# A change to a kernel

A Trainium2 kernel in raw Bass. Each change is traced through the code before it is run; then its result is given, and at the end why.

## The inputs

From the reference program:

~~~python
kernel_name = 'mk_prb_d1_jaxref_r8_9cd6d6'
~~~

The reference program's inputs, by name, type and shape:

~~~text
L0_attn_x: float32 [32, 256, 128]
L0_attn_W_x: float32 [256, 128]
L0_attn_b_x: float32 [256]
L0_attn_W_g: float32 [256, 128]
L0_attn_b_g: float32 [256]
L0_attn_conv_w: float32 [256, 1, 3]
L0_attn_conv_b: float32 [256]
L0_attn_A_raw: float32 [256, 16]
L0_attn_B_ssm: float32 [256, 16]
L0_attn_C_ssm: float32 [256, 16]
L0_attn_W_dt: float32 [256, 128]
L0_attn_b_dt: float32 [256]
L0_attn_W_out: float32 [128, 256]
L0_attn_b_out: float32 [128]
L0_attn_ln_g: float32 [128]
L0_attn_ln_b: float32 [128]
L0_ffn_W1: float32 [8, 128, 512]
L0_ffn_b1: float32 [8, 512]
L0_ffn_W2: float32 [8, 512, 128]
L0_ffn_b2: float32 [8, 128]
~~~

## The kernel

This version passes the check below. Parts that the changes do not touch are left out, as marked.

~~~python
from contextlib import ExitStack
import concourse.bass as bass
from concourse import mybir
ALU = mybir.AluOpType
ACT = mybir.ActivationFunctionType
AX_X = mybir.AxisListType.X
F32 = mybir.dt.float32
F32R = mybir.dt.float32r
BF16 = mybir.dt.bfloat16
I32 = mybir.dt.int32
U32 = mybir.dt.uint32
P = 128
Q = 32
NQ = P // Q
FT = 256
EPS = 1e-5
SOFT = 20.0
DT_MIN, DT_MAX = 0.001, 2.0
def ssm_moe_layer(nc, x, W_x, b_x, W_g, b_g, conv_w, conv_b, A_raw, B_ssm, C_ssm, W_dt, b_dt,
                  W_out, b_out, ln_g, ln_b, W1, b1, W2, b2, out):
    B, L, D = x.shape
    H, S = A_raw.shape
    E, _, DFF = W1.shape
    assert D == P and H % P == 0 and DFF % P == 0 and L % P == 0
    NTOK = B * L
    NT = NTOK // P
    HB = H // P
    KB = DFF // P
    NC = L // Q
    BC = B * NC
    CH = 512
    NCH = NTOK // CH
    TPC = CH // P
    NG = P // NQ
    NPAIR = HB * NG // 2
    PPB = NG // 2
    MAXT = (NTOK + E * (FT - 1)) // FT
    ROWS = (MAXT + 2) * FT
    QT = 4
    TQ = NT // QT
    NACT = 11
    GB = 4
    NGATE = B // GB
    FH = FT // P
    NPM = 6
    AVF = 3
    NYP = 8
    with ExitStack() as ctx:
        def sb(name, shape, dt=F32):
            return ctx.enter_context(nc.sbuf_tensor(name, shape, dt))
        def sem(name):
            return ctx.enter_context(nc.semaphore(name))
        xs_dram = nc.dram_tensor("sorted_tokens", [ROWS, D], F32).ap()
        ys_dram = nc.dram_tensor("sorted_outputs", [ROWS, D], F32).ap()
        RA = sb("RA", [P, NTOK])
        RB = sb("RB", [P, HB, NTOK])
        RC = sb("RC", [P, HB, NTOK])
        XN = RA[:, :].rearrange("p (t d) -> p t d", d=D)
        UT = [RA[:, :].rearrange("p (g c) -> p g c", g=NG), RC[:, 0, :].rearrange("p (g c) -> p g c", g=NG)]
        YT = [RC[:, 1, :], RA[:, :]]
        INTRA = RB[:, 0, :].rearrange("p (g m) -> p g m", m=P)
        NGRP = HB * NG
        INJ = RB[:, 1, 0:NGRP * NQ * S].rearrange("p (g m) -> p g m", m=NQ * S)
        READ = RB[:, 1, NGRP * NQ * S:NGRP * NQ * S + NPAIR * P].rearrange("p (r m) -> p r m", m=P)
        RR = sb("RR", [P, 7 * CH], F32R)
        xh = [RR[:, s * CH:(s + 1) * CH] for s in range(2)]
        xl = [RR[:, (2 + s) * CH:(3 + s) * CH] for s in range(2)]
        PW = RR[:, 4 * CH:4 * CH + 2 * 3 * HB * P].rearrange("p (v j m) -> p v j m", v=2, m=P)
        W1h = [RR[:, o * DFF:(o + 1) * DFF] for o in (0, 1, 4)]
        W1l = [RR[:, o * DFF:(o + 1) * DFF] for o in (2, 3, 5)]
        XT = RR[:, 6 * DFF:6 * DFF + 2 * FT]
        XTF = sb("XTF", [P, FT])
        AR = sb("AR", [P, 11 * CH])
        xin = [AR[:, s * CH:(s + 1) * CH].rearrange("p (t d) -> p t d", d=D) for s in range(2)]
        mb = [AR[:, (2 + s) * CH:(3 + s) * CH] for s in range(2)]
        eb = [AR[:, (4 + s) * CH:(5 + s) * CH] for s in range(2)]
        junk = AR[:, 6 * CH:7 * CH]
        W2S = [AR[:, s * DFF:(s + 1) * DFF].rearrange("p (k d) -> p k d", k=KB) for s in range(3)]
        W1RAW = [AR[:, 3 * CH:4 * CH], AR[:, 9 * CH:10 * CH], AR[:, 10 * CH:11 * CH]]
        def raw_slot(k):
            return k + 1 if k < 2 else 0 if k == 2 else k % 3
        def raw_loads(k):
            return sum(raw_slot(j) == raw_slot(k) for j in range(k + 1))
        HID = [AR[:, (4 + 2 * n) * CH:(6 + 2 * n) * CH].rearrange("p (k t) -> p k t", k=KB) for n in range(2)]
        XSIN = AR[:, 8 * CH:8 * CH + FT].rearrange("p (h d) -> p h d", h=FH)
        YSB = AR[:, 8 * CH + FT:9 * CH].rearrange("p (h d) -> p h d", h=FH)
        TG = AR[:, 9 * CH:11 * CH]
        identity = sb("identity", [P, P])
        vrows = sb("vrows", [8 + E * KB, P])
        VC = sb("VC", [P, 8 + E * KB])
        bx, bg, bdt, cb = (VC[:, 2 * n:2 * n + 2] for n in range(4))
        B1C = VC[:, 8:8 + E * KB].rearrange("p (e k) -> p e k", e=E)
        cw = sb("cw", [P, HB, 3])
# ... lines 94 to 127 left out
        FST = [sb(f"FST{k}", [P, 8, 6]) for k in range(2)]
        fs = [[sb(f"fs{n}_{k}", [P, 8]) for n in range(5)] for k in range(3)]
        o = [0]
        def carve(region, n, dt=F32):
            a = region[:, o[0]:o[0] + n]
            o[0] += n
            return a if dt == F32 else a.bitcast(dt)
        RC1 = RC[:, 1, :]
        ZERO = carve(RC1, 10 * D)
        ST = carve(RC1, NT * 6).rearrange("p (t k) -> p t k", k=6)
        lt = [carve(RC1, NT) for _ in range(12)]
        ti = carve(RC1, NT, I32)
        OH = carve(RC1, E * NT // 2, BF16)
        PI = carve(RC1, E * NT)
        PA = carve(RC1, E * NT)
        ONE = carve(RC1, E * NT)
        ULT = carve(RC1, P // 2, BF16)
        ONEB = carve(RC1, P // 2, BF16)
# ... lines 146 to 149 left out
        WRAW = carve(RC1, (3 * HB + HB) * D).rearrange("p (j d) -> p j d", d=D)
        NS2 = HB * S * (Q + 1)
        o[0] = 0
        EX = carve(RC1, NS2).rearrange("p (b s j) -> p b s j", b=HB, s=S)
        ER = carve(RC1, HB * S * Q).rearrange("p (b s j) -> p b s j", b=HB, s=S)
        KP = carve(RC1, HB * (2 * Q - 1)).rearrange("p (b j) -> p b j", b=HB)
        TA = carve(RC1, HB * (Q + 1) * Q)
        TB = carve(RC1, HB * (Q + 1) * Q)
        D0 = [AR[:, n * BC:(n + 1) * BC] for n in range(2)]
        SX = [AR[:, (2 + n) * BC:(3 + n) * BC] for n in range(2)]
        TB8 = 8
        NB8 = NT // TB8
        TC = TB8 * D
        def batch(region, k):
            return region[:, k * TC:(k + 1) * TC].rearrange("p (t d) -> p t d", d=D)
        NAR = NB8 // 2
        GA = [batch(AR[:, 2 * CH:], n) for n in range(NAR)] + [batch(RB[:, 0, 0:NTOK // 2], n) for n in range(NB8 - NAR)]
        TH = NTOK // 4
        VV = [batch(RB[:, 1, o4:], k) for o4 in (0, 2 * TH, TH, 3 * TH) for k in range(2)]
        assert NB8 == 8 and NG * P == NTOK // 2 and NG * NQ * S == NTOK // 4 and PPB * P == NTOK // 4
        PS = ctx.enter_context(nc.psum_tensor("PS", [P, 8, 512], F32))
        ps = [PS[:, n, :] for n in range(8)]
        lng_b = lng[:, :].rearrange("p (o d) -> p o d", o=1).broadcast_to([P, TB8, D])
        def vpsum(n, t):
            return ps[(2 * n + t // 4) % 8][:, (t % 4) * D:(t % 4 + 1) * D]
        s_x = [sem(f"x_loaded_{q}") for q in range(QT)]
        s_small = sem("small_loaded")
        s_wraw = sem("weights_loaded")
        s_const = sem("pool_constants")
        s_dve = sem("vector_chain")
        s_act = sem("scalar_chain")
        s_lnv = sem("variance_ready")
        s_lny = sem("rstd_estimate_ready")
        s_nmr = sem("scales_ready")
        s_nrm = sem("xn_quarter_ready_vector")
        s_nra = sem("xn_quarter_ready_scalar")
        s_wsh = sem("w1_high_ready")
        s_step = sem("pool_steps")
        s_step2 = sem("vector_steps")
        s_fg = sem("last_scaled")
        s_fp = sem("last_part_normalised_vector")
        s_actl = sem("last_log_ready")
        s_wt = sem("weights_transposed")
        s_wh = sem("weights_high_ready")
        s_wl = sem("weights_low_ready")
        s_vt = sem("vectors_transposed")
        s_vc = sem("vectors_ready")
        s_zero = sem("zero_tile_ready")
        s_fill = sem("sorted_tokens_cleared")
        s_oh = sem("one_hot_ready")
# ... lines 200 to 206 left out
        s_lo = [sem(f"chunk_low_ready_{s}") for s in range(2)]
        s_pr = [[sem(f"projected_{n}_{hb}") for hb in range(HB)] for n in ("dt", "u", "g")]
        s_min = [sem(f"clamped_ready_{hb}") for hb in range(HB)]
        s_dte = [sem(f"dt_bank_read_{hb}") for hb in range(HB)]
        s_ue = [sem(f"u_stored_{hb}") for hb in range(HB)]
        s_ge = [sem(f"z_stored_{hb}") for hb in range(HB)]
        s_exp = [sem(f"exp_ready_{hb}") for hb in range(HB)]
        s_ln = [sem(f"softplus_summed_{hb}") for hb in range(HB)]
        s_sig = sem("gate_piece_ready")
        s_asp = sem("a_softplus_input")
        s_asq = sem("a_softplus_done")
        s_earg = sem("exponents_ready")
        s_eexp = sem("decays_ready")
        s_jv = sem("iotas_ready")
        s_mat = sem("matrices_ready")
        s_w1 = [sem(f"w1_loaded_{s}") for s in range(3)]
        s_w2 = [sem(f"w2_loaded_{s}") for s in range(3)]
        s_ws = sem("w1_split")
        s_b2 = sem("b2_pair_ready")
        s_xs = sem("sorted_tile_loaded")
        s_tt = sem("sorted_tile_transposed")
        s_xtr = sem("sorted_tile_in_place")
        s_xlo = sem("sorted_tile_low_ready")
        s_m1 = [sem(f"expert_{n}_hidden") for n in "ab"]
        s_re = [sem(f"expert_{n}_relu") for n in "ab"]
        s_m2 = sem("expert_output_summed")
        s_ysb = sem("expert_output_in_sbuf")
        s_yad = sem("expert_bias_added")
# ... lines 235 to 258 left out
        ZR = 10
        XSR = ROWS // P
        NZ = -(-XSR // ZR)
        YR = (ROWS - NTOK) // P
# ... lines 263 to 273 left out
        NSMALL = len(small)
        def gate_cols(n):
            return slice(n * GB * L, (n + 1) * GB * L)
        def expert_bounds(eng):
            eng.wait_ge(s_bnd, 1)
            return [0] + [eng.value_load(tsi[0:1, e:e + 1], min_val=e, max_val=MAXT) for e in range(1, E + 1)]
        block = ctx.enter_context(nc.Block())
        @block.sync
        def _(sp):
            sp.sem_inc(s_yst, 16)
            for q in range(QT):
                sp.dma_start(XN[:, q * TQ:(q + 1) * TQ, :], x_v[:, q * TQ:(q + 1) * TQ, :]).then_inc(s_x[q], 16)
            for dst, src in small:
                sp.dma_start(dst, src, allow_slow_non_contiguous=True).then_inc(s_small, 16)
            sp.wait_ge(s_zero, 1)
            for n in range(NZ):
# ... lines 290 to 294 left out
            for k in range(2):
                sp.dma_start(W1RAW[raw_slot(k)], W1[k]).then_inc(s_w1[raw_slot(k)], 16)
            sp.wait_ge(s_nrm, 1)
            sp.wait_ge(s_nra, 1)
# ... lines 299 to 302 left out
            with sp.Fori(1, NCH // 2) as i:
                for s in range(2):
                    sp.wait_ge(s_xt[s], i)
                    sp.dma_start(xin[s], XN[:, bass.ds((i * 2 + s) * TPC, TPC), :]).then_inc(s_xin[s], 16)
            def load_w1(k):
                sp.dma_start(W1RAW[raw_slot(k)], W1[k % E]).then_inc(s_w1[raw_slot(k)], 16)
            def load_w2(k):
                sp.dma_start(W2S[k % 3], W2[k % E].rearrange("(k p) d -> p k d", p=P)).then_inc(s_w2[k % 3], 16)
                sp.dma_start(b2s[:, k % 3, :], b2[k % E:k % E + 1, :].broadcast_to([P, D])).then_inc(s_w2[k % 3], 16)
            bounds = expert_bounds(sp)
            sp.wait_ge(s_scat, 16 * NT)
            sp.dma_start(XSIN, xs_v[0]).then_inc(s_xs, 16)
            for s in range(2):
                sp.wait_ge(s_xt[s], NCH // 2)
                load_w2(s)
            sp.wait_ge(s_tt, 1)
            sp.dma_start(XSIN, xs_v[1]).then_inc(s_xs, 16)
            for hb in range(HB):
                sp.wait_ge(s_exp[hb], NCH)
                sp.wait_ge(s_dte[hb], NCH)
            load_w1(2)
            load_w2(2)
            w1_before = {1: [3], 2: [4, 5], 3: [6], 4: [7], 5: [8]}
            for g in range(E):
                if 1 <= g < E - 1:
                    sp.wait_ge(s_m2, bounds[g])
                    load_w2(g + 2)
                for k in w1_before.get(g, []):
                    if k == 4:
                        sp.wait_ge(s_earg, 1)
                    if k == 3 or k >= 6:
                        sp.wait_ge(s_ws, k if k == 3 else k - 2)
                    load_w1(k)
                with sp.Fori(bounds[g], bounds[g + 1]) as i:
                    sp.wait_ge(s_tt, i + 2)
                    sp.dma_start(XSIN, xs_v[bass.ds(i + 2, 1)].rearrange("o p h d -> p (o h) d")).then_inc(s_xs, 16)
                    sp.wait_ge(s_yad, i + 1)
                    sp.dma_start(ys_v[bass.ds(i, 1)].rearrange("o p h d -> p (o h) d"), YSB).then_inc(s_yst, 16)
            for n in range(NB8):
                if n % (NB8 // 2) == 0:
                    sp.wait_ge(s_yps, PPB if n == 0 else NPAIR)
                sp.dma_start(VV[n], x_v[:, n * TB8:(n + 1) * TB8, :]).then_inc(s_xr[n], 16)
            for n in range(NB8):
                if n == NB8 - 1:
                    sp.wait_ge(s_flast, 1)
                else:
                    sp.wait_ge(s_fo, n + 1)
                sp.dma_start(out_v[:, n * TB8:(n + 1) * TB8, :], VV[n]).then_inc(s_out, 16)
            sp.wait_ge(s_out, 16 * NB8)
        @block.gpsimd
        def _(pool):
            nc.gpsimd.memset(ZERO, 0.0).then_inc(s_zero, 1)
            nc.gpsimd.iota(jv[:, :], [[1, Q + 1]], base=0, channel_multiplier=0,
                           allow_small_or_imprecise_dtypes=True).then_inc(s_jv, 1)
            nc.gpsimd.iota(jr[:, :], [[-1, Q]], base=Q - 1, channel_multiplier=0,
                           allow_small_or_imprecise_dtypes=True).then_inc(s_jv, 1)
            nc.gpsimd.memset(identity[:, :], 0.0).then_inc(s_const, 1)
            nc.gpsimd.memset(ULT, 1.0).then_inc(s_const, 1)
            nc.gpsimd.memset(cmask[:, :], 1.0).then_inc(s_const, 1)
            pool.wait_ge(s_const, 3)
            nc.gpsimd.affine_select(out=identity[:, :], in_=identity[:, :], compare_op=ALU.not_equal, fill=1.0, base=0,
                                    pattern=[[-1, P]], channel_multiplier=1).then_inc(s_const, 1)
            nc.gpsimd.affine_select(out=ULT, in_=ULT, compare_op=ALU.is_gt, fill=0.0, base=0,
                                    pattern=[[1, P]], channel_multiplier=-1).then_inc(s_const, 1)
            nc.gpsimd.affine_select(out=cmask[:, :].rearrange("p (b c) -> p b c", c=NC),
                                    in_=cmask[:, :].rearrange("p (b c) -> p b c", c=NC), compare_op=ALU.is_gt,
                                    fill=0.0, base=0, pattern=[[0, B], [1, NC]], channel_multiplier=0).then_inc(s_const, 1)
            for q in range(QT):
                pool.wait_ge(s_nmr, q + 1)
                for t in range(q * TQ, (q + 1) * TQ - NACT):
                    ins = nc.gpsimd.tensor_scalar(XN[:, t, :], XN[:, t, :], mean[:, t:t + 1], rstd[:, t:t + 1],
                                                  ALU.subtract, ALU.mult)
                ins.then_inc(s_nrm, 1)
            pool.wait_ge(s_nrm, QT)
            pool.wait_ge(s_nra, QT)
            pool.wait_ge(s_pos, 1)
            pool.wait_ge(s_fill, 16 * (NZ + 2))
            for t in range(NT):
                nc.gpsimd.indirect_dma_start(out=xs_dram, out_offset=bass.IndirectOffsetOnAxis(ap=posi[:, t:t + 1], axis=0),
                                             in_=XN[:, t, :], in_offset=None).then_inc(s_scat, 16)
            def low_part(i):
                pool.wait_ge(s_xtr, i + 1)
                nc.gpsimd.tensor_tensor(XT[:, FT:2 * FT], XTF[:, :], XT[:, 0:FT].bitcast(F32), ALU.subtract
                                        ).then_inc(s_xlo, 1)
            bounds = expert_bounds(pool)
            low_part(0)
            for g in range(E):
                pool.wait_ge(s_w2[g % 3], 32 * (g // 3 + 1))
                pool.wait_ge(s_w2[(g + 1) % 3], 32 * ((g + 1) // 3 + 1))
                if g >= 1:
                    pool.wait_ge(s_yad, bounds[g])
                nc.gpsimd.tensor_tensor(b2p[:, :], b2s[:, g % 3, :], b2s[:, (g + 1) % 3, :], ALU.add).then_inc(s_b2, 1)
                pool.wait_ge(s_b2, 3 * g + 1)
                nc.gpsimd.tensor_scalar(b2p[:, :], b2p[:, :], 0.5, 0.0, ALU.mult, ALU.add).then_inc(s_b2, 1)
                pool.wait_ge(s_b2, 3 * g + 2)
                pool.wait_ge(s_small, 16 * NSMALL)
                nc.gpsimd.tensor_tensor(b2p[:, :], b2p[:, :], lnb[:, :], ALU.add).then_inc(s_b2, 1)
                pool.wait_ge(s_b2, 3 * g + 3)
                with pool.Fori(bounds[g], bounds[g + 1]) as i:
                    low_part(i + 1)
                    pool.wait_ge(s_ysb, i + 2)
                    nc.gpsimd.tensor_tensor(YSB, YSB, b2p[:, :].rearrange("p (o d) -> p o d", o=1).broadcast_to([P, FH, D]),
                                            ALU.add).then_inc(s_yad, 1)
            def gather(n):
                for t in range(TB8):
                    nc.gpsimd.indirect_dma_start(out=GA[n][:, t, :], out_offset=None, in_=ys_dram,
                                                 in_offset=bass.IndirectOffsetOnAxis(
                                                     ap=posi[:, n * TB8 + t:n * TB8 + t + 1], axis=0)).then_inc(s_gat[n], 16)
            def base(n):
                pool.wait_ge(s_gat[n], 16 * TB8)
                pool.wait_ge(s_xr[n], 16)
                nc.gpsimd.tensor_tensor(GA[n], GA[n], VV[n], ALU.add).then_inc(s_base, 1)
            pool.wait_ge(s_yst, bounds[E] * 16 + 16)
            pool.wait_ge(s_m2, bounds[E])
            pool.wait_ge(s_xs, bounds[E] * 16 + 32)
            pool.sem_inc(s_step, 1)
            pool.wait_ge(s_mat, 1)
            for n in range(NAR):
                gather(n)
            pool.wait_ge(s_yps, PPB)
            for n in range(NAR, NB8):
                gather(n)
# ... lines 425 to 427 left out
            for n in range(NAR, NB8):
                base(n)
            pool.wait_ge(s_base, NB8)
            for n in range(NB8 - 1):
                if n < NPM:
                    pool.wait_ge(s_fn, n + 1)
                    if n >= AVF:
                        pool.wait_ge(s_fp, n - AVF + 1)
                    nc.gpsimd.tensor_tensor(VV[n], VV[n], lng_b, ALU.mult).then_inc(s_fg, 1)
                pool.wait_ge(s_fg, n + 1)
                nc.gpsimd.tensor_tensor(VV[n], VV[n], GA[n], ALU.add).then_inc(s_fo, 1)
        @block.scalar
        def _(act):
            act.sem_inc(s_ysb, 1)
            nc.scalar.preload_act_table_set("natural_log_exp_and_others")
            act.dma_start(WRAW[:, 0:HB, :], W_dt.rearrange("(b p) d -> p b d", p=P)).then_inc(s_wraw, 16)
# ... lines 444 to 446 left out
            def quarter(q):
                act.wait_ge(s_lnv, q + 1)
                c = slice(q * TQ, (q + 1) * TQ)
                nc.scalar.activation(lt[5][:, c], lt[4][:, c], ACT.Ln).then_inc(s_act, 1)
                act.wait_ge(s_act, q + 1)
                nc.scalar.activation(lt[6][:, c], lt[5][:, c], ACT.Exp, scale=-0.5).then_inc(s_lny, 1)
            def normalise(q):
                act.wait_ge(s_nmr, q + 1)
                for t in range((q + 1) * TQ - NACT, (q + 1) * TQ):
                    ins = nc.scalar.activation(XN[:, t, :], XN[:, t, :], ACT.Identity, scale=rstd[:, t:t + 1],
                                               bias=nmr[:, t:t + 1])
                ins.then_inc(s_nra, 1)
# ... lines 459 to 466 left out
            def high(s, i):
                act.wait_ge(s_xt[s], i + 1)
                if not isinstance(i, int) or i:
                    act.wait_ge(s_pr[2][HB - 1], i * 2 + (s - 1))
                nc.scalar.activation(xh[s], ps[s], ACT.Copy).then_inc(s_hi[s], 1)
            def gate_input(c, odd):
                if odd:
                    act.wait_ge(s_pr[1][HB - 1], c + 1)
                    nc.scalar.activation(RB[:, HB - 1, bass.ds(c * CH, CH)], ps[4 + HB - 1], ACT.Identity,
                                         bias=bx[:, HB - 1:HB]).then_inc(s_ue[HB - 1], 1)
                for hb in range(HB):
                    act.wait_ge(s_pr[2][hb], c + 1)
                    nc.scalar.activation(RC[:, hb, bass.ds(c * CH, CH)], ps[6 + hb], ACT.Identity,
                                         bias=bg[:, hb:hb + 1]).then_inc(s_ge[hb], 1)
            def softplus(c, blocks=range(HB)):
                for hb in blocks:
                    act.wait_ge(s_min[hb], c + 1)
                    nc.scalar.activation(eb[hb], mb[hb], ACT.Exp).then_inc(s_exp[hb], 1)
                    act.wait_ge(s_exp[hb], c + 1)
                    nc.scalar.activation(eb[hb], eb[hb], ACT.Ln, bias=1.0, accum_out=acc1[:, hb, bass.ds(c, 1)]
                                         ).then_inc(s_ln[hb], 1)
# ... lines 488 to 493 left out
            act.wait_ge(s_vc, 1)
            bounds = expert_bounds(act)
            act.wait_ge(s_pos, 1)
            act.wait_ge(s_fill, 16 * (NZ + 2))
            softplus(0)
            high(0, 1)
            gate_input(0, False)
            softplus(1)
            with act.Fori(1, NCH // 2 - 1) as i:
                for s in range(2):
                    high(1 - s, i + s)
                    gate_input(i * 2 + (s - 1), s == 0)
                    softplus(i * 2 + s)
            high(1, NCH // 2 - 1)
            gate_input(NCH - 3, True)
            softplus(NCH - 2)
            gate_input(NCH - 2, False)
            def high_weights(k):
                act.wait_ge(s_w1[raw_slot(k)], 16)
                nc.scalar.activation(W1h[k], W1RAW[raw_slot(k)], ACT.Copy).then_inc(s_wsh, 1)
            high_weights(0)
            softplus(NCH - 1, [0])
            act.wait_ge(s_tt, 1)
            nc.scalar.activation(XTF[:, :], ps[0][:, 0:FT], ACT.Copy)
            act.wait_ge(s_pr[2][HB - 1], NCH)
            nc.scalar.activation(XT[:, 0:FT], ps[0][:, 0:FT], ACT.Copy).then_inc(s_xtr, 1)
            high_weights(1)
            gate_input(NCH - 1, True)
            softplus(NCH - 1, [1])
            nc.scalar.preload_act_table_set("sigmoid_and_others")
            NPIECE = HB * NGATE
            RCF = RC[:, :, :].rearrange("p b t -> p (b t)")
            def gate_piece(n):
                z = RCF[:, bass.ds(n * (GB * L), GB * L)]
                nc.scalar.activation(z, z, ACT.Sigmoid, scale=-1.0).then_inc(s_sig, 1)
            def place_tile(i):
                act.wait_ge(s_tt, i + 1)
                act.wait_ge(s_xlo, i)
                nc.scalar.activation(XTF[:, :], ps[4][:, 0:FT], ACT.Copy)
                nc.scalar.activation(XT[:, 0:FT], ps[4][:, 0:FT], ACT.Copy).then_inc(s_xtr, 1)
            for hb in range(HB):
# ... lines 535 to 537 left out
            for g in range(E):
                if g == 2:
                    with act.If(bounds[2] < NPIECE):
                        with act.Fori(bounds[2], NPIECE) as n:
                            gate_piece(n)
                    nc.scalar.preload_act_table_set("natural_log_exp_and_others")
                    act.wait_ge(s_earg, 1)
                    nc.scalar.activation(EX, EX, ACT.Exp)
                    nc.scalar.activation(ER, ER, ACT.Exp).then_inc(s_eexp, 1)
                with act.Fori(bounds[g], bounds[g + 1]) as i:
                    for n in range(2):
                        e = (g + n) % E
# ... lines 550 to 555 left out
                    if g < 2:
                        with act.If(i < NPIECE):
                            gate_piece(nc.s_assert_within(i, 0, NPIECE - 1, skip_runtime_bounds_check_because="the If"))
                    act.wait_ge(s_m2, i + 1)
                    act.wait_ge(s_yst, i * 16 + 16)
                    for h in range(FH):
                        ins = nc.scalar.activation(YSB[:, h, :], ps[5 + h][:, 0:D], ACT.Copy, scale=0.5)
                    ins.then_inc(s_ysb, 1)
            def again(n):
                act.wait_ge(s_base, n + 1)
                for t in range(TB8):
                    ti_ = n * TB8 + t
                    ins = nc.scalar.activation(VV[n][:, t, :], VV[n][:, t, :], ACT.Identity, scale=rstd[:, ti_:ti_ + 1],
                                               bias=nmr[:, ti_:ti_ + 1])
                ins.then_inc(s_xa, 1)
            AHEAD = 4
# ... lines 572 to 580 left out
            def apply(n):
                f = fs[n % 3]
                act.wait_ge(s_fr, n + 1)
                for t in range(TB8 if n < AVF else TB8 // 2):
                    ins = nc.scalar.activation(VV[n][:, t, :], vpsum(n, t), ACT.Identity,
                                               scale=f[3][:, t:t + 1], bias=f[4][:, t:t + 1])
                ins.then_inc(s_fn, 1)
# ... lines 588 to 599 left out
        def _(dve):
            count = [0]
            def link(ins):
                count[0] += 1
                ins.then_inc(s_dve, 1)
                dve.wait_ge(s_dve, count[0])
            V = nc.vector
# ... lines 607 to 613 left out
            def refine(v, y, a, b_):
                link(V.tensor_tensor(a, y, y, ALU.mult))
                link(V.tensor_tensor(b_, a, v, ALU.mult))
                link(V.tensor_scalar(a, b_, -0.5, 1.5, ALU.mult, ALU.add))
                link(V.tensor_tensor(y, y, a, ALU.mult))
            def variance(st, m, v, t1, t2):
                V.tensor_tensor(m, st[:, :, 1], st[:, :, 4], ALU.add)
                V.tensor_tensor(t1, st[:, :, 1], st[:, :, 4], ALU.subtract)
                link(V.tensor_tensor(v, st[:, :, 2], st[:, :, 5], ALU.add))
                link(V.scalar_tensor_tensor(t2, t1, 0.25, t1, ALU.mult, ALU.mult))
                V.tensor_scalar(m, m, 0.5, None, ALU.mult)
                link(V.scalar_tensor_tensor(t1, v, 1.0 / D, t2, ALU.mult, ALU.add))
            xd = lt[9][:, 0:2 * TQ].rearrange("p (t k) -> p t k", k=2)
            def statistics(q):
                c = slice(q * TQ, (q + 1) * TQ)
                dve.wait_ge(s_x[q], 16)
                for t in range(q * TQ, (q + 1) * TQ):
                    ins = V.bn_stats(ST[:, t, :], XN[:, t, :])
                link(ins)
                variance(ST[:, c, :], mean[:, c], lt[3][:, c], lt[1][:, c], lt[2][:, c])
                V.tensor_scalar(lt[4][:, c], lt[1][:, c], EPS, None, ALU.add).then_inc(s_lnv, 1)
            def scales(q):
                c = slice(q * TQ, (q + 1) * TQ)
                dve.wait_ge(s_lny, q + 1)
                link(V.tensor_copy(rstd[:, c], lt[6][:, c]))
                refine(lt[4][:, c], rstd[:, c], lt[7][:, c], lt[8][:, c])
                link(V.tensor_tensor(xd, XN[:, c, 0:2], mean[:, c].rearrange("p (t o) -> p t o", o=1).broadcast_to([P, TQ, 2]),
                                     ALU.subtract))
                V.scalar_tensor_tensor(nmr[:, c], mean[:, c], -1.0, rstd[:, c], ALU.mult, ALU.mult).then_inc(s_nmr, 1)
                link(V.tensor_tensor(xd, xd, rstd[:, c].rearrange("p (t o) -> p t o", o=1).broadcast_to([P, TQ, 2]),
                                     ALU.mult))
                link(V.tensor_tensor(lt[0][:, c], xd[:, :, 0], xd[:, :, 1], ALU.add))
# ... lines 646 to 667 left out
            def low(s, i):
                dve.wait_ge(s_hi[s], i + 1)
                V.tensor_tensor(xl[s], ps[s], xh[s].bitcast(F32), ALU.subtract).then_inc(s_lo[s], 1)
            dve.wait_ge(s_wh, 3 * HB)
            for n in range(3 * HB):
# ... lines 673 to 708 left out
            def clamp(c, hb):
                dve.wait_ge(s_pr[0][hb], c + 1)
                if not isinstance(c, int) or c:
                    dve.wait_ge(s_exp[hb], c)
                V.tensor_scalar(mb[hb], ps[2 + hb], bdt[:, hb:hb + 1], SOFT, ALU.add, ALU.min).then_inc(s_min[hb], 1)
                dve.wait_ge(s_min[hb], c + 1)
                V.scalar_tensor_tensor(junk, ps[2 + hb], bdt[:, hb:hb + 1], mb[hb], ALU.add, ALU.subtract,
                                       accum_out=acc2[:, hb, bass.ds(c, 1)]).then_inc(s_dte[hb], 1)
            def split_low(k):
                dve.wait_ge(s_wsh, k + 1)
                V.tensor_tensor(W1l[k % 3], W1RAW[raw_slot(k)], W1h[k % 3].bitcast(F32), ALU.subtract).then_inc(s_ws, 1)
            def step(s, i, last=False):
                c = i * 2 + s
                clamp(c, 0)
                if not last:
                    low(1 - s, i + s)
                clamp(c, 1)
                if last:
                    split_low(0)
                for hb in range(HB - s):
                    dve.wait_ge(s_pr[1][hb], c + 1)
                    V.tensor_scalar(RB[:, hb, bass.ds(c * CH, CH)], ps[4 + hb], bx[:, hb:hb + 1], None, ALU.add
                                    ).then_inc(s_ue[hb], 1)
            step(0, 0)
# ... lines 733 to 736 left out
            step(0, NCH // 2 - 1)
            step(1, NCH // 2 - 1, last=True)
            split_low(1)
            bounds = expert_bounds(dve)
            for hb in range(HB):
                dve.wait_ge(s_dte[hb], NCH)
                dve.wait_ge(s_ln[hb], NCH)
                dve.wait_ge(s_ue[hb], NCH)
            V.tensor_reduce(dtv[:, :, 0], acc1[:, :, :], AX_X, ALU.add)
            link(V.tensor_reduce(dtv[:, :, 1], acc2[:, :, :], AX_X, ALU.add))
            link(V.tensor_tensor(dtv[:, :, 0], dtv[:, :, 0], dtv[:, :, 1], ALU.add))
            link(V.tensor_scalar(dtv[:, :, 0], dtv[:, :, 0], 1.0 / NTOK, DT_MIN, ALU.mult, ALU.max))
            link(V.tensor_scalar(dtv[:, :, 0], dtv[:, :, 0], DT_MAX, None, ALU.min))
            dve.wait_ge(s_asq, 2)
            link(V.tensor_tensor(Aneg[:, :, :], sv[:, :, :], sv2[:, :, :], ALU.add))
            link(V.tensor_scalar(Aneg[:, :, :], Aneg[:, :, :], -1.0, None, ALU.mult))
            for hb in range(HB):
                link(V.tensor_scalar(aval[:, hb, :], Aneg[:, hb, :], dtv[:, hb, 0:1], None, ALU.mult))
            def split_weights(k):
                dve.wait_ge(s_w1[raw_slot(k)], 16 * raw_loads(k))
                if k >= 3:
                    dve.wait_ge(s_m2, bounds[k - 2])
                dve.sem_inc(s_step2, 1)
                V.tensor_copy(W1h[k % 3], W1RAW[raw_slot(k)]).then_inc(s_wsh, 1)
                split_low(k)
            dve.wait_ge(s_ws, 2)
            for hb in range(HB):
                for n in range(NGATE):
                    c = gate_cols(n)
                    u, z = RB[:, hb, c], RC[:, hb, c]
                    u3 = u.rearrange("p (b l) -> p b l", l=L)
                    t3 = TG.rearrange("p (b l) -> p b l", l=L)
                    link(V.tensor_scalar(TG, u, cwn[:, hb, 1:2], cbn[:, hb:hb + 1], ALU.mult, ALU.add))
                    link(V.scalar_tensor_tensor(t3[:, :, 1:L], u3[:, :, 0:L - 1], cwn[:, hb, 0:1], t3[:, :, 1:L],
                                                ALU.mult, ALU.add))
# ... lines 772 to 774 left out
                    link(V.tensor_tensor(TG, TG, z, ALU.mult))
                    link(V.tensor_tensor(z, u, TG, ALU.subtract))
                    if hb == 0 and n == 0:
                        dve.wait_ge(s_scat, 16 * NT)
                        dve.wait_ge(s_xin[0], 16 * NCH // 2)
                        dve.wait_ge(s_xin[1], 16 * NCH // 2)
                    w = GB * NC
                    link(V.transpose(UT[hb][:, :, n * w:(n + 1) * w].rearrange("p g c -> p c g"),
                                     z.rearrange("p (c i) -> p c i", i=Q)))
                    if hb == 0 and n == 0:
                        split_weights(2)
            dve.wait_ge(s_jv, 2)
            av = aval[:, :, :].rearrange("p b (s o) -> p b s o", o=1)
            for hb in range(HB):
                V.tensor_tensor(EX[:, hb], av[:, hb].broadcast_to([P, S, Q + 1]),
                                jv[:, :].rearrange("p (o j) -> p o j", o=1).broadcast_to([P, S, Q + 1]), ALU.mult)
                ins = V.tensor_tensor(ER[:, hb], av[:, hb].broadcast_to([P, S, Q]),
                                      jr[:, :].rearrange("p (o j) -> p o j", o=1).broadcast_to([P, S, Q]), ALU.mult)
            ins.then_inc(s_earg, 1)
            V.memset(INTRA.rearrange("p g m -> p (g m)"), 0.0)
            V.memset(INJ.rearrange("p g m -> p (g m)"), 0.0)
            V.memset(KP.rearrange("p b j -> p (b j)"), 0.0)
            V.memset(READ.rearrange("p g m -> p (g m)"), 0.0)
            dve.wait_ge(s_const, 6)
            link(V.tensor_copy(bop[:, :], bo[:, :]))
            link(V.tensor_tensor(bor[:, :], bo[:, :], bop[:, :], ALU.subtract))
            V.tensor_copy(bop[Q:2 * Q, :], bor[Q:2 * Q, :])
            link(V.tensor_copy(bop[2 * Q:, :], bor[2 * Q:, :]))
            link(V.tensor_tensor(bor[2 * Q:, :], bor[2 * Q:, :], bop[2 * Q:, :], ALU.subtract))
            link(V.tensor_copy(bop[2 * Q:, :], bor[2 * Q:, :]))
            link(V.tensor_reduce(half4[:, :, :], identity[:, :].rearrange("p (q h s) -> p h q s", q=NQ, h=2), AX_X, ALU.add))
            link(V.tensor_reduce(half[:, :], half4[:, :, :], AX_X, ALU.add))
            for k in range(3, E + 1):
                split_weights(k)
            dve.wait_ge(s_eexp, 1)
            V.tensor_scalar(sv[:, :, :], EX[:, :, :, 1], -1.0, None, ALU.add)
            link(V.tensor_scalar(sv2[:, :, :], Aneg[:, :, :], 1e-6, None, ALU.add))
            link(V.reciprocal(sv2[:, :, :], sv2[:, :, :]))
            link(V.tensor_tensor(sv[:, :, :], sv[:, :, :], sv2[:, :, :], ALU.mult))
            link(V.tensor_tensor(sv[:, :, :], sv[:, :, :], Bssm[:, :, :], ALU.mult))
            link(V.tensor_tensor(sv2[:, :, :], sv[:, :, :], Cssm[:, :, :], ALU.mult))
            KT = TA[:, 0:HB * Q * S].rearrange("p (b j s) -> p b j s", b=HB, s=S)
            for hb in range(HB):
                ins = V.tensor_tensor(KT[:, hb], EX[:, hb, :, 0:Q].rearrange("p s j -> p j s"),
                                      sv2[:, hb, :].rearrange("p (o s) -> p o s", o=1).broadcast_to([P, Q, S]), ALU.mult)
            link(ins)
# ... lines 821 to 823 left out
            TO = TA[:, 0:HB * Q * Q].rearrange("p (b i j) -> p b i j", b=HB, j=Q)
            TT = TB[:, 0:HB * Q * Q].rearrange("p (b g i) -> p b g i", b=HB, i=Q)
# ... lines 826 to 835 left out
            IE = TA[:, 0:HB * S * Q].rearrange("p (b s j) -> p b s j", b=HB, s=S)
            IT = TB[:, 0:HB * S * Q].rearrange("p (b g s) -> p b g s", b=HB, s=S)
# ... lines 838 to 848 left out
            RD = TA.rearrange("p (b i x) -> p b i x", b=HB, x=Q)
# ... lines 850 to 860 left out
            RT = TB.rearrange("p (r a i) -> p a r i", a=2, i=Q + 1)
# ... lines 862 to 869 left out
            link(V.tensor_tensor(A32[:, :], AP2[:, 0, :], AP2[:, 1, :], ALU.add))
            dve.wait_ge(s_re[0], bounds[E] * KB)
            for n in range(2):
                ins = V.memset(ps[n][:, 0:BC].rearrange("p (b c) -> p b c", c=NC)[:, :, 0], 0.0)
            ins.then_inc(s_mat, 1)
            def y_piece(hb, n):
                if n == 0:
                    dve.wait_ge(s_yev, (hb + 1) * PPB)
                w = BC // NYP
                V.transpose(YT[hb][:, n * w * Q:(n + 1) * w * Q].rearrange("p (c i) -> p c i", i=Q),
                            UT[hb][:, :, n * w:(n + 1) * w].rearrange("p g c -> p c g")).then_inc(s_ytr, 1)
            dve.wait_ge(s_m2, bounds[E])
            for r in range(NPAIR):
                if r >= 2:
# ... lines 884 to 892 left out
            def sums(n):
                st, f = FST[n % 2], fs[n % 3]
                for t in range(TB8):
                    if t % 4 == 0:
                        dve.wait_ge(s_po, 2 * n + t // 4 + 1)
                    ins = V.bn_stats(st[:, t, :], vpsum(n, t))
                link(ins)
                if n >= 3:
                    dve.wait_ge(s_fn, n - 2)
                variance(st[:, :, :], f[0][:, :], f[1][:, :], f[2][:, :], f[4][:, :])
                V.tensor_scalar(f[1][:, :], f[2][:, :], EPS, None, ALU.add).then_inc(s_fv, 1)
# ... lines 904 to 936 left out
        def _(pe):
            T = nc.tensor
# ... lines 939 to 943 left out
            R = 8 + E * KB
            T.transpose(ps[2][:, 0:R], vrows[:, :], identity[0:R, 0:R]).then_inc(s_vt, 1)
            pe.wait_ge(s_oh, 1)
            T.matmul(ps[6], ULT, OH, start=True, stop=True).then_inc(s_rank, 1)
            T.matmul(ps[7], ONEB, OH, start=True, stop=True).then_inc(s_rank, 1)
            def transpose_tile(i, bank):
                pe.wait_ge(s_xs, i * 16 + 16)
                for h in range(FH):
                    ins = T.transpose(ps[bank][:, h * P:(h + 1) * P], XSIN[:, h, :], identity[:, :])
                ins.then_inc(s_tt, 1)
            def transpose_chunk(s, i):
                pe.wait_ge(s_xin[s], (i + 1) * 16)
                if not isinstance(i, int) or i:
                    pe.wait_ge(s_lo[s], i)
                for t in range(TPC):
                    ins = T.transpose(ps[s][:, t * P:(t + 1) * P], xin[s][:, t, :], identity[:, :])
                ins.then_inc(s_xt[s], 1)
            def project(s, i, parts=range(3)):
                c = i * 2 + s
                pe.wait_ge(s_lo[s], i + 1)
                for j in parts:
                    free = (s_dte, s_ue, s_ge)[j]
                    for hb in range(HB):
                        if not isinstance(c, int) or c:
                            pe.wait_ge(free[hb], c)
                        n, bank = j * HB + hb, ps[2 + 2 * j + hb]
                        T.matmul(bank, PW[:, 0, n, :], xh[s], start=True, stop=False)
                        T.matmul(bank, PW[:, 0, n, :], xl[s], start=False, stop=False)
                        T.matmul(bank, PW[:, 1, n, :], xh[s], start=False, stop=True).then_inc(s_pr[j][hb], 1)
            pe.wait_ge(s_wl, 2)
            transpose_chunk(0, 0)
            transpose_chunk(1, 0)
            pe.wait_ge(s_vc, 1)
            project(0, 0, [0, 1])
            pe.wait_ge(s_pos, 1)
            project(0, 0, [2])
            bounds = expert_bounds(pe)
            transpose_chunk(0, 1)
            project(1, 0)
            with pe.Fori(1, NCH // 2 - 1) as i:
                transpose_chunk(1, i)
                project(0, i)
                transpose_chunk(0, i + 1)
                project(1, i)
            i = NCH // 2 - 1
            transpose_chunk(1, i)
            project(0, i)
            transpose_tile(0, 0)
            project(1, i)
            for hb in range(HB):
                pe.wait_ge(s_dte[hb], NCH)
            for g in range(E):
                if g == 0:
                    pe.wait_ge(s_ws, 1)
                    pe.wait_ge(s_w2[0], 32)
                with pe.Fori(bounds[g], bounds[g + 1]) as i:
                    pe.wait_ge(s_xlo, i + 1)
                    for n in range(2):
                        slot = (g + n) % 3
                        if n == 1:
                            pe.wait_ge(s_ws, g + 2)
                        for k in range(KB):
                            bank = ps[2 * n + k // 2][:, (k % 2) * FT:(k % 2 + 1) * FT]
                            w = slice(k * P, (k + 1) * P)
                            T.matmul(bank, W1h[slot][:, w], XT[:, 0:FT], start=True, stop=False)
                            T.matmul(bank, W1h[slot][:, w], XT[:, FT:2 * FT], start=False, stop=False)
                            T.matmul(bank, W1l[slot][:, w], XT[:, 0:FT], start=False, stop=True).then_inc(s_m1[n], 1)
                    if g == 0:
                        pe.wait_ge(s_ue[0], NCH)
                    transpose_tile(i + 1, 4)
                    if g == 0:
                        pe.wait_ge(s_ue[1], NCH)
                        pe.wait_ge(s_ge[0], NCH)
                    pe.wait_ge(s_ysb, i + 1)
                    for n in range(2):
# ... lines 1019 to 1021 left out
                        for k in range(KB):
                            pe.wait_ge(s_re[n], i * KB + (k + 1))
                            for h in range(FH):
                                ins = T.matmul(ps[5 + h][:, 0:D], HID[n][:, k, h * P:(h + 1) * P], W2S[slot][:, k, :],
                                               start=(n == 0 and k == 0), stop=(n == 1 and k == KB - 1))
                    ins.then_inc(s_m2, 1)
            pe.wait_ge(s_mat, 1)
            def inject(r):
                hb, rp = divmod(r, PPB)
                if r >= 2:
                    pe.wait_ge(s_scan, r - 1)
                for ab in range(2):
                    g = 2 * rp + ab
                    u = UT[hb][:, g, :].rearrange("p (b c) -> p b c", c=NC)[:, :, 0:NC - 1]
                    dst = ps[r % 2][64 * ab:64 * ab + 64, 0:BC].rearrange("p (b c) -> p b c", c=NC)[:, :, 1:NC]
                    ins = T.matmul(dst, INJ[:, hb * NG + g, :], u, start=True, stop=True)
                ins.then_inc(s_inj, 1)
            inject(0)
            for r in range(NPAIR):
# ... lines 1041 to 1045 left out
                if r == 1:
                    pe.wait_ge(s_xtr, bounds[E] + 1)
                    pe.wait_ge(s_ysb, bounds[E] + 1)
                banks = [ps[2 + 2 * (r % 3) + ab][:, 0:BC] for ab in range(2)]
                for ab in range(2):
                    g = 2 * rp + ab
                    T.matmul(banks[ab], INTRA[:, hb * NG + g, :], UT[hb][:, g, :], start=True, stop=False)
                pe.wait_ge(s_scan, r + 1)
                for ab in range(2):
                    rows = slice(64 * ab, 64 * ab + 64)
                    ins = T.matmul(banks[ab], READ[rows, r, :], SX[r % 2][rows, :], start=False, stop=True)
                ins.then_inc(s_yps, 1)
            pe.wait_ge(s_yev, NPAIR)
# ... lines 1059 to 1073 left out
_INS = ['x', 'W_x', 'b_x', 'W_g', 'b_g', 'conv_w', 'conv_b', 'A_raw', 'B_ssm', 'C_ssm', 'W_dt', 'b_dt', 'W_out', 'b_out',
        'ln_g', 'ln_b']
_INS = ['L0_attn_' + n for n in _INS] + ['L0_ffn_' + n for n in ('W1', 'b1', 'W2', 'b2')]
_OUTS = [((32, 256, 128), 'float32')]
def kernel(**inputs):
# ... lines 1079 to 1084 left out
    for name in _INS:
        a = _np.ascontiguousarray(inputs[name])
        arrays[f"in_{name}_dram"] = a
        args.append(nc.dram_tensor(f"in_{name}_dram", a.shape, _mybir.dt.from_np(a.dtype), kind="ExternalInput").ap())
    for i, (shape, dtype) in enumerate(_OUTS):
        dt = _mybir.dt.from_np(_np.dtype(dtype))
        args.append(nc.dram_tensor(f"out_{i}_dram", shape, dt, kind="ExternalOutput").ap())
# ... lines 1092 to 1096 left out
~~~

## The check

Each version is built for the chip and then run in the instruction-level simulator with its race detector on. The run must end, and the outputs must be finite and agree with the reference within bounds. A version can fail by a data race, a semaphore race, a deadlock, NaN or inf, wrong values, a read of memory that it has not written, or a refusal by the build. The simulator fills memory that was never written with NaN and refuses most reads of bytes that still belong to an earlier tile. The race detector takes semaphore waits and drains, with what follows from them, as order. Queue order serves between TensorE's matmuls and transposes, except in the row-tile case below; on another engine it does not order a compute instruction's write after an earlier compute instruction's read, whatever the distance. It also counts as data races, when nothing orders them, two engines on one PSUM bank and 32-partition quadrant, reads included; two matmuls from different row tiles of one tiling mode into one bank and quadrant; and two Pool instructions in which different Q7 cores both read or both write the same 16 partitions, the cores being counted from each operand's start partition. A wait on an engine's compute instruction covers its earlier compute instructions. Most reads of SBUF or PSUM bytes last written under another tensor's name are refused, padding included.

## Change 1, to the kernel above

~~~diff
--- before.py
+++ after.py
@@ -76,9 +76,10 @@
         eb = [AR[:, (4 + s) * CH:(5 + s) * CH] for s in range(2)]
         junk = AR[:, 6 * CH:7 * CH]
         W2S = [AR[:, s * DFF:(s + 1) * DFF].rearrange("p (k d) -> p k d", k=KB) for s in range(3)]
-        W1RAW = [AR[:, 3 * CH:4 * CH], AR[:, 9 * CH:10 * CH], AR[:, 10 * CH:11 * CH]]
+        RAWX = sb("RAWX", [P, DFF])
+        W1RAW = [AR[:, 3 * CH:4 * CH], AR[:, 9 * CH:10 * CH], AR[:, 10 * CH:11 * CH], RAWX[:, :]]
         def raw_slot(k):
-            return k + 1 if k < 2 else 0 if k == 2 else k % 3
+            return k + 1 if k < 2 else 0 if k % 2 == 0 else 3
         def raw_loads(k):
             return sum(raw_slot(j) == raw_slot(k) for j in range(k + 1))
         HID = [AR[:, (4 + 2 * n) * CH:(6 + 2 * n) * CH].rearrange("p (k t) -> p k t", k=KB) for n in range(2)]
@@ -184,6 +185,8 @@
         s_nrm = sem("xn_quarter_ready_vector")
         s_nra = sem("xn_quarter_ready_scalar")
         s_wsh = sem("w1_high_ready")
+        s_wph = sem("later_w1_high_ready")
+        s_wps = sem("later_w1_split")
         s_step = sem("pool_steps")
         s_step2 = sem("vector_steps")
         s_fg = sem("last_scaled")
@@ -219,7 +222,7 @@
         s_eexp = sem("decays_ready")
         s_jv = sem("iotas_ready")
         s_mat = sem("matrices_ready")
-        s_w1 = [sem(f"w1_loaded_{s}") for s in range(3)]
+        s_w1 = [sem(f"w1_loaded_{s}") for s in range(4)]
         s_w2 = [sem(f"w2_loaded_{s}") for s in range(3)]
         s_ws = sem("w1_split")
         s_b2 = sem("b2_pair_ready")
@@ -321,18 +324,18 @@
                 sp.wait_ge(s_exp[hb], NCH)
                 sp.wait_ge(s_dte[hb], NCH)
             load_w1(2)
+            load_w1(3)
             load_w2(2)
-            w1_before = {1: [3], 2: [4, 5], 3: [6], 4: [7], 5: [8]}
             for g in range(E):
                 if 1 <= g < E - 1:
                     sp.wait_ge(s_m2, bounds[g])
                     load_w2(g + 2)
-                for k in w1_before.get(g, []):
-                    if k == 4:
-                        sp.wait_ge(s_earg, 1)
-                    if k == 3 or k >= 6:
-                        sp.wait_ge(s_ws, k if k == 3 else k - 2)
-                    load_w1(k)
+                if 1 <= g <= E - 3:
+                    if g == 1:
+                        sp.wait_ge(s_ws, 3)
+                    else:
+                        sp.wait_ge(s_wps, g - 1)
+                    load_w1(g + 3)
                 with sp.Fori(bounds[g], bounds[g + 1]) as i:
                     sp.wait_ge(s_tt, i + 2)
                     sp.dma_start(XSIN, xs_v[bass.ds(i + 2, 1)].rearrange("o p h d -> p (o h) d")).then_inc(s_xs, 16)
@@ -398,6 +401,14 @@
                 pool.wait_ge(s_small, 16 * NSMALL)
                 nc.gpsimd.tensor_tensor(b2p[:, :], b2p[:, :], lnb[:, :], ALU.add).then_inc(s_b2, 1)
                 pool.wait_ge(s_b2, 3 * g + 3)
+                if 1 <= g < E - 1:
+                    k = g + 2
+                    pool.wait_ge(s_m2, bounds[g])
+                    pool.wait_ge(s_w1[raw_slot(k)], 16 * raw_loads(k))
+                    nc.gpsimd.tensor_copy(W1h[k % 3], W1RAW[raw_slot(k)]).then_inc(s_wph, 1)
+                    pool.wait_ge(s_wph, k - 2)
+                    nc.gpsimd.tensor_tensor(W1l[k % 3], W1RAW[raw_slot(k)], W1h[k % 3].bitcast(F32), ALU.subtract
+                                            ).then_inc(s_wps, 1)
                 with pool.Fori(bounds[g], bounds[g + 1]) as i:
                     low_part(i + 1)
                     pool.wait_ge(s_ysb, i + 2)
@@ -513,13 +524,12 @@
                 nc.scalar.activation(W1h[k], W1RAW[raw_slot(k)], ACT.Copy).then_inc(s_wsh, 1)
             high_weights(0)
             softplus(NCH - 1, [0])
+            gate_input(NCH - 1, True)
+            high_weights(1)
+            softplus(NCH - 1, [1])
             act.wait_ge(s_tt, 1)
             nc.scalar.activation(XTF[:, :], ps[0][:, 0:FT], ACT.Copy)
-            act.wait_ge(s_pr[2][HB - 1], NCH)
             nc.scalar.activation(XT[:, 0:FT], ps[0][:, 0:FT], ACT.Copy).then_inc(s_xtr, 1)
-            high_weights(1)
-            gate_input(NCH - 1, True)
-            softplus(NCH - 1, [1])
             nc.scalar.preload_act_table_set("sigmoid_and_others")
             NPIECE = HB * NGATE
             RCF = RC[:, :, :].rearrange("p b t -> p (b t)")
@@ -754,9 +764,6 @@
                 link(V.tensor_scalar(aval[:, hb, :], Aneg[:, hb, :], dtv[:, hb, 0:1], None, ALU.mult))
             def split_weights(k):
                 dve.wait_ge(s_w1[raw_slot(k)], 16 * raw_loads(k))
-                if k >= 3:
-                    dve.wait_ge(s_m2, bounds[k - 2])
-                dve.sem_inc(s_step2, 1)
                 V.tensor_copy(W1h[k % 3], W1RAW[raw_slot(k)]).then_inc(s_wsh, 1)
                 split_low(k)
             dve.wait_ge(s_ws, 2)
@@ -804,8 +811,6 @@
             link(V.tensor_copy(bop[2 * Q:, :], bor[2 * Q:, :]))
             link(V.tensor_reduce(half4[:, :, :], identity[:, :].rearrange("p (q h s) -> p h q s", q=NQ, h=2), AX_X, ALU.add))
             link(V.tensor_reduce(half[:, :], half4[:, :, :], AX_X, ALU.add))
-            for k in range(3, E + 1):
-                split_weights(k)
             dve.wait_ge(s_eexp, 1)
             V.tensor_scalar(sv[:, :, :], EX[:, :, :, 1], -1.0, None, ALU.add)
             link(V.tensor_scalar(sv2[:, :, :], Aneg[:, :, :], 1e-6, None, ALU.add))
@@ -988,8 +993,8 @@
             i = NCH // 2 - 1
             transpose_chunk(1, i)
             project(0, i)
+            project(1, i)
             transpose_tile(0, 0)
-            project(1, i)
             for hb in range(HB):
                 pe.wait_ge(s_dte[hb], NCH)
             for g in range(E):
@@ -1000,8 +1005,10 @@
                     pe.wait_ge(s_xlo, i + 1)
                     for n in range(2):
                         slot = (g + n) % 3
-                        if n == 1:
+                        if n == 1 and g < 2:
                             pe.wait_ge(s_ws, g + 2)
+                        elif n == 1:
+                            pe.wait_ge(s_wps, g - 1)
                         for k in range(KB):
                             bank = ps[2 * n + k // 2][:, (k % 2) * FT:(k % 2 + 1) * FT]
                             w = slice(k * P, (k + 1) * P)
~~~

### Trace

1. Hunks in order.
- `RAWX` adds [P, DFF] F32 and becomes `W1RAW[3]`. `raw_slot` now gives k=0→1, 1→2, 2→0, 3→3, 4→0, 5→3, 6→0, 7→3, 8→0.
- New semaphores are `s_wph`, `s_wps` and a fourth `s_w1`.
- SP issues `load_w1(3)` early, then `load_w1(g + 3)` for g = 1..E-3.
- Pool takes the copy and low split for k = g+2, g = 1..E-2.
- ACT moves the first tile's placement after `gate_input(NCH - 1, True)`, `high_weights(1)` and the last softplus, and drops an explicit `s_pr` wait.
- DVE drops the k≥3 splits, the `s_m2` wait and `s_step2`.
- PE moves `transpose_tile(0, 0)` after `project(1, i)` and waits on `s_wps` for g≥2.

2. Sizes. The output shape gives B=32, L=256, NTOK=8192, NCH=16. The old `w1_before` ends at k=8, so E=8. `RR` has 7·CH columns; PW spans 4·CH to 4·CH+1536, which is 7·CH with HB=2. Then DFF=CH=512 and KB=4. `RAWX` costs 2048 bytes per partition. Printed large tensors (RA 32 KiB, RB 64, RC 64, RR 14, XTF 1, AR 22) come to 197 KiB. Lines 94 to 127 hold other tensors, so the total cannot be formed; a small risk remains.

3. Does each expert's raw tile get loaded once with the right count? Loads are k=0,1 (slots 1,2), then 2, 3, then g=1..5 give 4..8. `raw_loads` gives k=3:1, 4:2, 5:2, 6:3, 7:3, 8:4. Pool at g=1 waits `s_w1[3] >= 16`, at g=2 `s_w1[0] >= 32`, at g=6 `s_w1[0] >= 64`. Counts match.

4. Can a load overwrite a slot still being read? g=1 loads k=4 into slot 0 after `sp.wait_ge(s_ws, 3)`, which is DVE's split of k=2; its earlier copy is covered too. g=2 loads k=5 into slot 3 after `s_wps >= 1`, Pool's split of k=3. g=3 needs 2 (k=4) for slot 0; g=5 needs 4 (k=6) for k=8. All right. Two loads of one slot are never in flight together, since each split first waited for its own load, so no wait on `s_w1` is ambiguous.

5. Slot 0 is AR[3CH:4CH], also `mb[1]`. Its first load comes after `s_exp[hb]` and `s_dte[hb]` reach NCH, the last readers of `mb`. Slot 3 is fresh memory written by DMA before Pool's read, under the name RAWX. Slots 1 and 2 lie in TG; the first TG write follows `dve.wait_ge(s_ws, 2)`, and ACT's reads precede `s_wsh` 2. Dropping the `s_earg` wait on SP is sound, because no later load touches TG.

6. Does Pool overwrite weights in use? At g=1, k=3 goes to slot 0, last used by PE in group 0. At g=2, k=4 goes to slot 1, used in groups 0 and 1. At g=6, k=8 goes to slot 2, used by experts 4/5 groups. `pool.wait_ge(s_m2, bounds[g])` covers every PE instruction of tiles below bounds[g]. For older writers: `min_val=e` says bounds[1] ≥ 1, so `s_m2` reached implies PE passed `s_ws >= 2`, ordering ACT's and DVE's writes of slot 0. For k=5, slot 2, PE in group 1 passed `s_ws >= 3`. That closes the write-after-write question as well, provided groups hold tiles, which the printed bound suggests and the old PE waits inside the loop needed too.

7. Does PE read finished weights? g=0 and 1 wait `s_ws` 2 and 3. g=2 waits `s_wps >= 1` (k=3), g=7 waits 6, and Pool makes exactly six increments, the last for k=8 in slot 2, and (7+1)%3=2. Operand n=0 of group g was waited for as n=1 of group g-1.

8. Pool's internal order. `tensor_copy` increments `s_wph`; the subtract waits `s_wph >= k - 2`, so k=3 gives 1. Copy then read-back is therefore semaphore-ordered. Operands are SBUF, 128 partitions, same start; an F32R output from Pool already exists in `low_part`, and subtraction with a bitcast F32 view as well. Whether the copy rounds to F32R on Pool as on DVE: the Trainium skill does not say; the output dtype carries the conversion in both, so a difference looks unlikely.

9. Could Pool's new block stall the loop? At the head of group g, Pool already waited `s_yad >= bounds[g]`, which follows `s_ysb`, hence `s_m2`. PE's tile bounds[g] needs `s_xlo` bounds[g]+1, given by `low_part(i + 1)` in the previous group's last trip, and `s_wps` g-1, given in Pool's group g-1. The raw load k=g+2 is issued at SP's group g-1 head, behind `s_m2` at `bounds[g-1]` and, for k≥5, `s_wps` g-2 from Pool's group g-2 (for k=4, `s_ws` 3). For k=3 it is issued before the loop. No cycle.

10. ACT tail. XT occupies RR[6CH:7CH], which is the end of PW. The removed `act.wait_ge(s_pr[2][HB - 1], NCH)` is replaced by the same wait inside `gate_input(NCH - 1, True)`: c+1 = NCH for hb=1. `high_weights(1)` writes `xh[1]`, again behind that wait. `split_low(1)` writes `xl[1]` after `s_wsh` 2, and `split_weights(2)` overwrites PW after it. Closed.

11. Does the ACT reordering deadlock? `project(1, 7)` needs `s_ge`, `s_ue`, `s_dte` at 15 and `s_lo[1]` at 8. `s_ge` 15 comes from `gate_input(NCH - 2, False)`, earlier on ACT; clamps need `s_exp` 15, from `softplus(NCH - 2)`. DVE `split_low(0)` needs `s_wsh` 1, issued before the wait. `split_low(1)` comes after DVE's last clamp, so the later `softplus(NCH - 1, [1])` still receives `s_min`.

12. PSUM bank 0: `transpose_tile(0, 0)` follows PE's `s_lo[0] >= 8` wait in `project(0, i)`, which covers DVE's read and through `s_hi` ACT's. PE's first expert matmul into bank 0 waits `s_xlo >= 1`, after ACT's placement. SP's wait on `s_tt` 1 is merely later.

13. DVE without the `s_m2` waits. Its next printed work touches RC1, RB and small tensors, with `s_eexp` still awaited. The memset of ps[0] and ps[1] keeps `s_re[0]`, and D0/SX over W2S keep `dve.wait_ge(s_m2, bounds[E])`. Lines 821 to 869 are partly left out and not judged. No printed wait names `s_step2`, or `s_ws` above 3.

14. Pool gathers into GA[0] = AR[2CH:4CH], over slot 0, which Pool itself read for k=8. Queue order does not order that. `pool.wait_ge(s_m2, bounds[E])` does: PE reached it only after `s_wps >= 6`. DVE's older read and TG are behind `s_mat`.

15. Weighing: no fault is found. The riskiest new access is Pool's write of `W1h[k % 3]` while PE streams experts, closed by `pool.wait_ge(s_m2, bounds[g])`. The leftover risks are the unseen SBUF total and omitted lines. The forecast is a pass.

Verdict before the run: it passes the check (chance of passing: 83 in 100).

### Result

The version passed the check. It also gave the right result on a Trainium2 chip.

## Why change 1 passed

A near version failed with a semaphore race:

~~~text
SemaphoreRace: Pool (I-793) increments semaphore 114:w1_high_ready from 3 to 4 and is not ordered after DVE (I-2707)'s wait for it >= 3, which can be met by DVE (I-2705) (incremented it to 3) and also by this update: on hardware the wait may pass after either.
~~~

From that version to this one:

~~~diff
--- before.py
+++ after.py
@@ -186,4 +186,6 @@
         s_nra = sem("xn_quarter_ready_scalar")
         s_wsh = sem("w1_high_ready")
+        s_wph = sem("later_w1_high_ready")
+        s_wps = sem("later_w1_split")
         s_step = sem("pool_steps")
         s_step2 = sem("vector_steps")
@@ -330,5 +332,8 @@
                     load_w2(g + 2)
                 if 1 <= g <= E - 3:
-                    sp.wait_ge(s_ws, g + 2)
+                    if g == 1:
+                        sp.wait_ge(s_ws, 3)
+                    else:
+                        sp.wait_ge(s_wps, g - 1)
                     load_w1(g + 3)
                 with sp.Fori(bounds[g], bounds[g + 1]) as i:
@@ -401,8 +406,8 @@
                     pool.wait_ge(s_m2, bounds[g])
                     pool.wait_ge(s_w1[raw_slot(k)], 16 * raw_loads(k))
-                    nc.gpsimd.tensor_copy(W1h[k % 3], W1RAW[raw_slot(k)]).then_inc(s_wsh, 1)
-                    pool.wait_ge(s_wsh, k + 1)
+                    nc.gpsimd.tensor_copy(W1h[k % 3], W1RAW[raw_slot(k)]).then_inc(s_wph, 1)
+                    pool.wait_ge(s_wph, k - 2)
                     nc.gpsimd.tensor_tensor(W1l[k % 3], W1RAW[raw_slot(k)], W1h[k % 3].bitcast(F32), ALU.subtract
-                                            ).then_inc(s_ws, 1)
+                                            ).then_inc(s_wps, 1)
                 with pool.Fori(bounds[g], bounds[g + 1]) as i:
                     low_part(i + 1)
@@ -1001,6 +1006,8 @@
                     for n in range(2):
                         slot = (g + n) % 3
-                        if n == 1:
+                        if n == 1 and g < 2:
                             pe.wait_ge(s_ws, g + 2)
+                        elif n == 1:
+                            pe.wait_ge(s_wps, g - 1)
                         for k in range(KB):
                             bank = ps[2 * n + k // 2][:, (k % 2) * FT:(k % 2 + 1) * FT]
~~~

The easiest place to break is the counting when weight splitting moves from DVE to Pool partway through. DVE still handles k=2: `V.tensor_copy(...).then_inc(s_wsh, 1)` raises `s_wsh` to 3, and `split_low` waits for 3.

Before its first copy, for k=3, Pool waits on `s_m2` at `bounds[1]` and on the load in slot 3. PE finishes group 0 with `s_ws` at 2. That load is issued by the early `load_w1(3)`. Neither wait requires DVE to have made its third increment, or to have passed its wait for 3.

In the near version Pool's copy incremented `s_wsh` too. The message names exactly this: Pool's update from 3 to 4 is not ordered after DVE (I-2707)'s wait for >= 3, which DVE (I-2705) or Pool could meet. The rule, from the message and the check, is that an increment which a wait did not count, and by which the wait could also be met, must be ordered after that wait or after the increments that it counted.

The line that keeps this version right is `.then_inc(s_wph, 1)` with `pool.wait_ge(s_wph, k - 2)`. Likewise `s_wps` keeps Pool's splits out of `s_ws`, whose waits for 3 on SP and PE now count only ACT-fed and DVE splits, all incremented by DVE. A race on `s_ws` in the near version is likely but not named by the message.

The data order holds through `pool.wait_ge(s_m2, bounds[g])`, the `s_w1` counts and PE's `s_wps` waits.

The trace in hindsight. Steps 3, 4, 6, 7 and 9 decided it: loads, slot reuse, weights in use, readiness and absence of a cycle. The recounts agree: six Pool splits, k=3 to 8; `s_w1[0]` reaches 64; PE's last `s_wps` wait is 6.

There is a gap: no step asked why Pool needs its own `s_wph` and `s_wps`, so the near version's race was not examined. Steps 7 and 8 only count them.

The result settles step 2's space doubt, which rested on left-out declarations, step 8's guess about a Pool copy into F32R, and step 13's unseen lines, as far as the check and the chip run reach. Step 6 leaned on groups holding tiles; for k=5 the order also follows from Pool's earlier `s_w1[0]` wait, since `load_w1(4)` followed `s_ws` 3.

To carry over. When later rounds of a job move to another engine, check whether its increments share a semaphore with waits the first engine still has to pass. Unless the later increments are ordered after each such wait, or after the increments that it counts, the later rounds need semaphores of their own.
